# A change to a kernel

A Trainium2 kernel in Tile for eight cores. Each change is traced through the code before it is run; then its result is given, and at the end why.

## The inputs

From the reference program:

~~~python
kernel_name = 'mk_hybrid_d1_jaxref_r8_6378d1'
~~~

The reference program's inputs, by name, type and shape, before any split over the cores:

~~~text
L0_attn_a_x: bfloat16 [2, 1024, 512]
L0_attn_a_bv_q: bfloat16 [4, 128]
L0_attn_a_bv_k: bfloat16 [4, 128]
L0_attn_a_bv_v: bfloat16 [4, 128]
L0_attn_b_Wqkv: bfloat16 [512, 544]
L0_attn_b_Wo: bfloat16 [512, 512]
L0_ffn_weight: bfloat16 [512, 512]
L0_ffn_bias: bfloat16 [512]
L0_ffn_gate_w: bfloat16 [8, 512]
L0_ffn_in_channel_scale: bfloat16 [8, 512]
L0_ffn_out_channel_scale: bfloat16 [8, 512]
~~~

## The kernel

This version passes the check below.

~~~python
import numpy as np
import ml_dtypes
import concourse.bass as bass
from concourse import mybir
BF = mybir.dt.bfloat16
F32 = mybir.dt.float32
I32 = mybir.dt.int32
AF = mybir.ActivationFunctionType
OP = mybir.AluOpType
AX = mybir.AxisListType
EPS = 1e-5
NEG = -1e30
QLIM2 = 225.0
KLIM2 = 16.0
GROUPS = [list(range(8))]
def input_shard_spec():
    return {"L0_attn_a_x": ("core_a", None, None)}
def _tables():
    bf = ml_dtypes.bfloat16
    own = np.zeros((8, 128, 800), np.float32)
    for pid in range(8):
        j = pid % 4
        for ii in range(32):
            own[pid, 4 * ii + j, ii] = 1.0
        for r in range(32):
            for p in range(128):
                jj, ii = p // 32, p % 32
                if 4 * ii + jj > 4 * r + j:
                    for g in range(4):
                        own[pid, 32 * g + r, 32 + p] = NEG
                if p > 4 * r + j:
                    own[pid, r, 160 + p] = NEG
        kk = np.arange(512)
        kpos = 128 * (kk // 128) + 4 * (kk % 32) + (kk % 128) // 32
        qpos = 4 * np.arange(128) + j
        own[pid, :, 288:800] = np.where(kpos[None, :] > qpos[:, None], NEG, 0.0)
    com = np.zeros((128, 260 + 1024 + 2048 + 1024), np.float32)
    com[:, 0:128] = np.eye(128)
    rr = np.zeros((128, 4, 32))
    for p in range(128):
        rr[p, :, p % 32] = 1.0
    com[:, 128:256] = rr.reshape(128, 128)
    for p in range(128):
        if p % 32 < 16:
            com[p, 256 + p // 32] = 1.0
    kc = np.zeros((128, 8, 128))
    qc = np.zeros((128, 2, 8, 128))
    sm = np.zeros((128, 8, 128))
    slopes = np.array([2.0 ** (-0.25 * (h + 1)) for h in range(32)], np.float64).astype(np.float32)
    hi = slopes.astype(bf).astype(np.float32)
    lo = (slopes - hi).astype(bf).astype(np.float32)
    p = np.arange(128)
    klo = 4 * (p % 32) + p // 32
    for g in range(4):
        b = 32 * g + 16
        for kb in range(8):
            kc[b + 0, kb] = 128 * kb
            kc[b + 1, kb] = 128 * kb
            kc[b + 2, kb] = klo
            kc[b + 3, kb] = klo
            kc[b + 4, kb] = 1.0
            kc[b + 5, kb] = 1.0
        for m in range(8):
            h = 4 * m + g
            qc[b + 0, :, m] = hi[h]
            qc[b + 1, :, m] = lo[h]
            qc[b + 2, :, m] = hi[h]
            qc[b + 3, :, m] = lo[h]
            for hf in range(2):
                qc[b + 4, hf, m] = -slopes[h] * 4 * (128 * hf + np.arange(128))
            sm[h, m, b + 5] = 1.0
    com[:, 260:1284] = kc.reshape(128, 1024)
    com[:, 1284:3332] = qc.reshape(128, 2048)
    com[:, 3332:4356] = sm.reshape(128, 1024)
    return own.astype(bf), com.astype(bf)
def kernel(tc, ins, outs):
    nc = tc.nc
    own_np, com_np = _tables()
    own_d = nc.inline_tensor(own_np, name="own_tab")
    com_d = nc.inline_tensor(com_np, name="com_tab")
    idf_np = np.zeros((128, 130), np.float32)
    idf_np[:, 0:128] = np.eye(128)
    idf_np[:, 128] = (np.arange(128) % 32) < 16
    idf_np[:, 129] = 0.25 * idf_np[:, 128]
    idf_d = nc.inline_tensor(idf_np, name="idf_tab")
    x_in = ins["L0_attn_a_x"]
    with tc.sbuf_pool(name="sb", bufs=1) as sb, tc.sbuf_pool(name="wk", bufs=2) as wk, tc.sbuf_pool(
        name="pp", bufs=6
    ) as pp, tc.psum_pool(name="psc", bufs=2) as psc, tc.psum_pool(name="pav", bufs=2) as pav, tc.psum_pool(
        name="pgen", bufs=2
    ) as pgen:
        pidg = nc.gpsimd.partition_id()
        own = sb.tile([128, 800], BF, name="own")
        nc.gpsimd.dma_start(out=own[:], in_=own_d[bass.ds(pidg, 1)].squeeze(0))
        RG = {}
        x = sb.tile([128, 8, 512], BF, name="x")
        com = sb.tile([128, 4356], BF, name="com")
        xr = x_in[0].rearrange("(n p) d -> p n d", p=128)
        nc.sync.dma_start(out=x[:, 0:1], in_=xr[:, 0:1])
        nc.scalar.dma_start(out=x[:, 1:2], in_=xr[:, 1:2])
        nc.sync.dma_start(out=x[:, 2:4], in_=xr[:, 2:4])
        nc.scalar.dma_start(out=com[:, 0:260], in_=com_d[:, 0:260])
        idf = sb.tile([128, 130], F32, name="idf")
        bvr = sb.tile([4, 3, 128], BF, name="bvr")
        for i, k in enumerate("qkv"):
            nc.sync.dma_start(out=bvr[:, i], in_=ins["L0_attn_a_bv_" + k][:, :])
        nc.scalar.dma_start(out=idf[:], in_=idf_d[:, :])
        gwr = sb.tile([8, 512], BF, name="gwr")
        nc.sync.dma_start(out=gwr[:], in_=ins["L0_ffn_gate_w"][:, :])
        nc.sync.dma_start(out=x[:, 4:6], in_=xr[:, 4:6])
        nc.sync.dma_start(out=x[:, 6:8], in_=xr[:, 6:8])
        wraw = sb.tile([128, 4, 512], BF, name="wraw")
        nc.sync.dma_start(out=wraw[:], in_=ins["L0_ffn_weight"][:, :].rearrange("(n p) d -> p n d", p=128))
        wqr = sb.tile([128, 4, 544], BF, name="wqr")
        nc.sync.dma_start(out=wqr[:], in_=ins["L0_attn_b_Wqkv"][:, :].rearrange("(n p) d -> p n d", p=128))
        bir = sb.tile([4, 128], BF, name="bir")
        nc.sync.dma_start(out=bir[:], in_=ins["L0_ffn_bias"][:].rearrange("(b p) -> b p", b=4))
        ics = sb.tile([8, 512], BF, name="ics")
        nc.sync.dma_start(out=ics[:], in_=ins["L0_ffn_in_channel_scale"][:, :])
        ocs = sb.tile([8, 512], BF, name="ocs")
        nc.sync.dma_start(out=ocs[:], in_=ins["L0_ffn_out_channel_scale"][:, :])
        nc.sync.dma_start(out=com[:, 260:4356], in_=com_d[:, 260:4356])
        wo = sb.tile([128, 4, 512], BF, name="wo")
        nc.sync.dma_start(out=wo[:], in_=ins["L0_attn_b_Wo"][:, :].rearrange("(n p) c -> p n c", p=128))
        bib = sb.tile([128, 512], BF, name="bib")
        nc.sync.dma_start(out=bib[:], in_=ins["L0_ffn_bias"][:].partition_broadcast(128))
        ident = com[:, 0:128]
        RM = com[:, 128:256].rearrange("p (a b) -> p a b", a=4)
        gsel = com[:, 256:260]
        KC = com[:, 260:1284].rearrange("p (k c) -> p k c", k=8)
        QC = com[:, 1284:3332].rearrange("p (f m q) -> p f m q", f=2, m=8)
        SELM = com[0:32, 3332:4356].rearrange("p (m c) -> p m c", m=8)
        SEL = own[:, 0:32]
        LB = own[:, 32:160]
        LA = own[:, 160:288]
        MASKN = own[:, 288:800]
        nhalf = sb.tile([128, 8], F32, name="nhalf")
        nc.gpsimd.memset(nhalf[:], -0.5)
        onesb = sb.tile([128, 128], BF, name="onesb")
        nc.vector.memset(onesb[:], 1.0)
        ones512 = sb.tile([128, 128], BF, name="ones512")
        nc.vector.memset(ones512[:], 1.0 / 512.0)
        onesf = sb.tile([128, 1], F32, name="onesf")
        nc.vector.memset(onesf[:], 1.0)
        wqp = sb.tile([128, 4, 32, 32], BF, name="wqp")
        wkv = sb.tile([128, 4, 4, 32], BF, name="wkv")
        kvc = sb.tile([128, 4, 32], BF, name="kvc")
        rmask = idf[:, 128:129]
        kmask = idf[:, 129:130]
        VA = sb.tile([128, 8, 32], BF, name="VA")
        nc.gpsimd.memset(VA[:], 1.0)
        wz = sb.tile([128, 512], BF, name="wz")
        nc.vector.memset(wz[:], 0.0)
        scratch = pav.tile([128, 512], F32, name="scratch", tag="av")
        early = [True]
        tail = [False, 0]
        wn = [0]
        fm = [False]
        def warm(n, src):
            if n == 0:
                return
            to = scratch if early[0] else pav.tile([128, 512], F32, name="wt", tag="av") if tail[0] else gen([128, 512], name="wt")
            for _ in range(n):
                nc.tensor.matmul(to[:, 0 : src.shape[1]], lhsT=wz[:, 0:128], rhs=src, start=True, stop=True)
        def gen(shape, dt=F32, name="g"):
            tail[1] += 1
            if tail[0] and tail[1] % 2:
                return psc.tile(shape, dt, name=name, tag="sc")
            return pgen.tile(shape, dt, name=name, tag="gen")
        xn = sb.tile([128, 8, 512], BF, name="xn")
        kT = sb.tile([128, 4, 8, 128], BF, name="kT")
        qT = sb.tile([128, 4, 2, 128], BF, name="qT")
        xqT = sb.tile([128, 4, 2, 128], BF, name="xqT")
        ab = sb.tile([4, 3], F32, name="ab")
        bsg = sb.tile([4, 3, 128], F32, name="bsg")
        cT = sb.tile([128, 3, 4], F32, name="cT")
        tiny = sb.tile([4, 1], F32, name="tiny")
        nc.vector.memset(tiny[:], 1.2e-38)
        al4 = sb.tile([4, 3, 4], F32, name="al4")
        def binds():
            nc.scalar.activation(bsg[:], bvr[:], AF.Sign, bias=tiny[:])
            junk = sb.tile([4, 128], F32, name="junk")
            for i in range(3):
                nc.scalar.activation(junk[:], bvr[:, i], AF.Abs, scale=1.0 / 128.0, accum_out=ab[:, i : i + 1])
            for i in range(3):
                nc.gpsimd.tensor_scalar(al4[:, i], idf[0:4, 0:4], ab[:, i : i + 1], 0.0, op0=OP.mult, op1=OP.add)
            yield
            pt = gen([128, 3, 4])
            for i in range(3):
                nc.tensor.matmul(pt[:, i], lhsT=bsg[:, i], rhs=al4[:, i], start=True, stop=True)
            nc.vector.tensor_copy(cT[:], pt[:])
            nc.vector.tensor_tensor(cT[:, 0], cT[:, 0], cT[:, 1], op=OP.mult)
            nc.vector.tensor_scalar(cT[:, 2], cT[:, 2], 0.5, None, op0=OP.mult)
            yield
        SC = 4.0 * 128 ** (-0.5) / 2.0
        def ln0(hf):
            st = []
            for t2 in range(0, 4, 2):
                bs = wk.tile([128, 2, 6], F32, name="bs")
                mv = wk.tile([128, 2, 2], F32, name="mv")
                for t in range(2):
                    nc.vector.bn_stats(bs[:, t], x[:, 4 * hf + t2 + t])
                for t in range(2):
                    nc.vector.bn_aggr(mv[:, t], bs[:, t])
                ve = wk.tile([128, 2], F32, name="ve0")
                nc.vector.tensor_scalar(ve[:], mv[:, :, 1], EPS, None, op0=OP.add)
                r = wk.tile([128, 2], F32, name="r0")
                nc.gpsimd.tensor_tensor(r[:], ve[:], nhalf[:, 0:2], op=OP.pow)
                st.append((mv, r))
                yield
            for t2 in range(0, 4, 2):
                mv, r = st[t2 // 2]
                kb = 4 * hf + t2
                nm = wk.tile([128, 2], F32, name="nm0")
                nc.vector.scalar_tensor_tensor(nm[:], mv[:, :, 0], -1.0, r[:], op0=OP.mult, op1=OP.mult)
                for t in range(2):
                    nc.vector.tensor_scalar(xn[:, kb + t], x[:, kb + t], r[:, t : t + 1], nm[:, t : t + 1], op0=OP.mult, op1=OP.add)
                yield
                pk = psc.tile([128, 2, 4, 128], BF, name="pk", tag="sc")
                for t in range(2):
                    for h in range(4):
                        nc.tensor.transpose(pk[:, t, h], xn[:, kb + t, 128 * h : 128 * h + 128], ident)
                if hf == 0:
                    warm(2, xn[:, kb + 1])
                yield
                kv2 = kT[:, :, kb : kb + 2].rearrange("p h t c -> p t h c")
                nc.scalar.copy(kv2, pk[:])
                yield
        def attnA(hf, res):
            for h in range(4):
                eng, jj = nc.vector, RG["jv"]
                own_cols = kT[:, h, 4 * hf : 4 * hf + 4].rearrange("p t (i f) -> p t i f", f=4)[:, :, :, bass.ds(jj, 1)].squeeze(3)
                eng.tensor_scalar(
                    qT[:, h, hf].rearrange("p (t i) -> p t i", t=4), own_cols, cT[:, 0, h : h + 1], 0.0, op0=OP.mult, op1=OP.add
                )
            acc = pav.tile([128, 4, 128], F32, name="acc", tag="av")
            nkb = 4 * hf + 4
            first = [True]
            prev = None
            def sums(info, P):
                for z in range(2):
                    kb, q0, n = info[z]
                    for h in range(4):
                        vh = xn[:, kb, 128 * h : 128 * h + 128]
                        nc.tensor.matmul(acc[:, h, q0:128], lhsT=vh, rhs=onesb[:, 0:n], start=first[0], stop=False, skip_group_check=True)
                        first[0] = False
                        nc.tensor.matmul(acc[:, h, q0:128], lhsT=vh, rhs=P[:, z, h * n : h * n + n], start=False, stop=(kb == nkb - 1), skip_group_check=True)
            yield
            for kb2 in range(0, nkb, 2):
                ps = psc.tile([128, 2, 512], F32, name="psA", tag="sc")
                P = pp.tile([128, 2, 512], BF, name="PA", tag="P")
                info = []
                for z in range(2):
                    kb = kb2 + z
                    q0 = max(0, 32 * (kb - 4 * hf))
                    n = 128 - q0
                    diag = kb >= 4 * hf
                    pv = ps[:, z, 0 : 4 * n].rearrange("p (h q) -> p h q", h=4)
                    for h in range(4):
                        nc.tensor.matmul(pv[:, h], lhsT=kT[:, h, kb], rhs=qT[:, h, hf, q0:128], start=(h == 0), stop=False, skip_group_check=True)
                    if diag:
                        nc.tensor.matmul(pv[:, :, 0:32], lhsT=LA, rhs=RM, start=False, stop=True, skip_group_check=True)
                    info.append((kb, q0, n))
                if info[0][2] == info[1][2]:
                    nc.scalar.activation(P[:], ps[:], AF.Tanh, scale=SC)
                else:
                    for z in range(2):
                        w = 4 * info[z][2]
                        nc.scalar.activation(P[:, z, 0:w], ps[:, z, 0:w], AF.Tanh, scale=SC)
                if prev is not None:
                    sums(*prev)
                prev = (info, P)
                if kb2 == 0:
                    pr = gen([128, 4, 4, 32])
                    for t in range(4):
                        for h in range(4):
                            nc.tensor.matmul(pr[:, h, t], lhsT=x[:, 4 * hf + t, 128 * h : 128 * h + 128], rhs=SEL, start=(t == 0 and h == 0), stop=True, skip_group_check=True)
                    nc.scalar.copy(xqT[:, :, hf], pr[:].rearrange("p h t i -> p h (t i)"))
                yield
            sums(*prev)
            yield
            x1 = res
            for h in range(4):
                nc.vector.scalar_tensor_tensor(x1[:, h, hf], acc[:, h], cT[:, 2, h : h + 1], xqT[:, h, hf], op0=OP.mult, op1=OP.add)
            yield
        wbT = sb.tile([128, 4, 512], BF, name="wbT")
        gw1 = sb.tile([128, 4, 8], BF, name="gw1")
        biT = sb.tile([128, 4], F32, name="biT")
        wm = sb.tile([128, 544], BF, name="wm")
        def prep_gate():
            gs = sb.tile([8, 1], F32, name="gs")
            gwc = sb.tile([8, 512], BF, name="gwc")
            nc.scalar.activation(gwc[:], gwr[:], AF.Copy, scale=-1.0 / 512.0, accum_out=gs[:])
            nc.scalar.activation(gwc[:], gwr[:], AF.Identity, bias=gs[:])
            yield
            pg = gen([128, 5, 8], BF)
            for b in range(4):
                nc.tensor.transpose(pg[:, b], gwc[:, 128 * b : 128 * b + 128], ident[0:8, 0:8])
            nc.tensor.transpose(pg[:, 4, 0:4], bir[:], ident[0:4, 0:4])
            nc.vector.tensor_copy(gw1[:], pg[:, 0:4])
            nc.vector.tensor_copy(biT[:], pg[:, 4, 0:4])
            yield
        def prep_w():
            for hb in range(4):
                pw = gen([128, 4, 128], BF)
                for ob in range(4):
                    nc.tensor.transpose(pw[:, ob], wraw[:, ob, 128 * hb : 128 * hb + 128], ident)
                nc.scalar.activation(wbT[:, hb], pw[:].rearrange("p a b -> p (a b)"), AF.Sign)
                if hb % 2 == 1:
                    yield
        def win(t, c0):
            return bass.AP(t.tensor, t.offset + c0, [list(t.ap[0]), [16, 16], [1, 32]])
        def prep_qkv():
            pm = gen([128, 512])
            pm2 = gen([128, 32])
            for b in range(4):
                nc.tensor.matmul(pm2[:], lhsT=ones512[:], rhs=wqr[:, b, 512:544], start=(b == 0), stop=(b == 3))
            for b in range(4):
                nc.tensor.matmul(pm[:], lhsT=ones512[:], rhs=wqr[:, b, 0:512], start=(b == 0), stop=(b == 3))
            nc.scalar.copy(wm[:, 512:544], pm2[:])
            nc.scalar.copy(wm[:, 0:512], pm[:])
            yield
            nc.gpsimd.tensor_tensor(kvc[:], wqr[:, :, 512:544], wm[:, 512:544].unsqueeze(1).to_broadcast([128, 4, 32]), op=OP.subtract)
            nc.gpsimd.tensor_copy(wkv[:], kvc[:].unsqueeze(2).to_broadcast([128, 4, 4, 32]))
            yield
        def prep_win(eng, mh, b):
            eng.tensor_tensor(wqp[:, b, 16 * mh : 16 * mh + 16], win(wqr[:, b], 256 * mh), win(wm[:], 256 * mh), op=OP.subtract)
        def ffn1(x1, x2, wn):
            f2 = lambda t: t.rearrange("p b f q -> p b (f q)")
            pm = gen([128, 256], name="pm2")
            for b in range(4):
                nc.tensor.matmul(pm[:], lhsT=ones512[:], rhs=f2(x1[:])[:, b], start=(b == 0), stop=(b == 3))
            pms = wk.tile([128, 256], BF, name="pms2")
            nc.scalar.copy(pms[:], pm[:])
            ss, r = stats2(x1, lambda b: gw1[:, b], 8, wn)
            yield
            mx = wk.tile([128, 2], F32, name="mx2")
            nc.vector.reduce_max(mx[:], ss[:, :, 2:10], axis=AX.X)
            sd = wk.tile([128, 2, 8], F32, name="sd2")
            nc.vector.tensor_tensor(sd[:], ss[:, :, 2:10], mx[:].unsqueeze(2).to_broadcast([128, 2, 8]), op=OP.subtract)
            e = wk.tile([128, 2, 8], F32, name="e2")
            sm = wk.tile([128, 2], F32, name="sm2")
            for f in range(2):
                nc.scalar.activation(e[:, f], sd[:, f], AF.Exp, scale=r[:, f : f + 1], accum_out=sm[:, f : f + 1])
            xc = wk.tile([128, 4, 256], BF, name="xc2")
            nc.vector.tensor_tensor(xc[:], f2(x1[:]), pms[:].unsqueeze(1).to_broadcast([128, 4, 256]), op=OP.subtract)
            yield
            rc = wk.tile([128, 2], F32, name="rc2")
            nc.vector.reciprocal(rc[:], sm[:])
            rr = wk.tile([128, 2], F32, name="rr2")
            nc.vector.tensor_tensor(rr[:], rc[:], r[:], op=OP.mult)
            rt = wk.tile([128, 2, 2, 8], BF, name="rt2")
            nc.vector.tensor_tensor(rt[:, 0], e[:], rc[:].unsqueeze(2).to_broadcast([128, 2, 8]), op=OP.mult)
            nc.vector.tensor_tensor(rt[:, 1], e[:], rr[:].unsqueeze(2).to_broadcast([128, 2, 8]), op=OP.mult)
            prt = gen([8, 2, 2, 128], BF, name="prt2")
            for z in range(2):
                for f in range(2):
                    nc.tensor.transpose(prt[:, z, f], rt[:, z, f], ident)
            rT = wk.tile([8, 2, 256], BF, name="rT2")
            nc.vector.tensor_copy(rT[:], prt[:].rearrange("p z f q -> p z (f q)"))
            yield
            xpb = wk.tile([128, 4, 256], BF, name="xpb2")
            for b in range(4):
                nc.gpsimd.tensor_scalar(xpb[:, b], f2(x1[:])[:, b], 1.0, biT[:, b : b + 1], op0=OP.mult, op1=OP.add)
            hT = wk.tile([128, 4, 256], BF, name="hT2")
            for b2 in range(0, 4, 2):
                pi = gen([128, 2, 256], name="pi2")
                for b in range(2):
                    nc.tensor.matmul(pi[:, b], lhsT=ics[:, 128 * (b2 + b) : 128 * (b2 + b) + 128], rhs=rT[:, 0], start=True, stop=True)
                nc.vector.tensor_tensor(hT[:, b2 : b2 + 2], xc[:, b2 : b2 + 2], pi[:], op=OP.mult)
            po = psc.tile([128, 4, 256], F32, name="po2", tag="sc")
            for b in range(4):
                nc.tensor.matmul(po[:, b], lhsT=ocs[:, 128 * b : 128 * b + 128], rhs=rT[:, 1], start=True, stop=True)
            osc = wk.tile([128, 4, 256], F32, name="osc2")
            nc.scalar.copy(osc[:], po[:])
            yield
            t = wk.tile([128, 4, 256], BF, name="t2")
            for o2 in range(0, 4, 2):
                pmn = gen([128, 2, 256], name="pmn2")
                for b in range(4):
                    for ob in range(2):
                        nc.tensor.matmul(pmn[:, ob], lhsT=wbT[:, b, 128 * (o2 + ob) : 128 * (o2 + ob) + 128], rhs=hT[:, b], start=(b == 0 and ob == 0), stop=(b == 3), skip_group_check=True)
                nc.vector.tensor_tensor(t[:, o2 : o2 + 2], pmn[:], osc[:, o2 : o2 + 2], op=OP.mult)
            for o2 in range(0, 4, 2):
                nc.vector.tensor_tensor(f2(x2[:])[:, o2 : o2 + 2], t[:, o2 : o2 + 2], xpb[:, o2 : o2 + 2], op=OP.add)
            yield
        def stats2(xT, cols, n, wn):
            st = gen([128, 2, 18], name="st2")
            for f in range(2):
                for b in range(4):
                    nc.tensor.matmul(st[:, f, 0:1], lhsT=xT[:, b, f], rhs=ones512[:, 0:1], start=(b == 0 and f == 0), stop=(b == 3), skip_group_check=True)
                for b in range(4):
                    nc.tensor.matmul(st[:, f, 2 : 2 + n], lhsT=xT[:, b, f], rhs=cols(b), start=False, stop=(b == 3), skip_group_check=True)
            sq = wk.tile([128, 4, 2, 128], BF, name="sq2")
            for f in range(2):
                nc.vector.tensor_tensor(sq[:, :, f], xT[:, :, f], xT[:, :, f], op=OP.mult)
                for b in range(4):
                    nc.tensor.matmul(st[:, f, 1:2], lhsT=sq[:, b, f], rhs=ones512[:, 0:1], start=False, stop=(b == 3), skip_group_check=True)
            warm(wn, sq[:, 0:2].rearrange("p a b c -> p (a b c)"))
            ss = wk.tile([128, 2, 18], F32, name="ss2")
            nc.vector.tensor_copy(ss[:, :, 0 : 2 + n], st[:, :, 0 : 2 + n])
            nv = wk.tile([128, 2, 2], F32, name="nv2")
            nc.vector.tensor_tensor(nv[:, 0], ss[:, :, 0], ss[:, :, 0], op=OP.mult)
            nc.vector.scalar_tensor_tensor(nv[:, 1], ss[:, :, 1], EPS, nv[:, 0], op0=OP.add, op1=OP.subtract)
            r = wk.tile([128, 2], F32, name="r2")
            nc.gpsimd.tensor_tensor(r[:], nv[:, 1], nhalf[:, 0:2], op=OP.pow)
            return ss, r
        def ffn2(xT, sq, res, wn):
            evict = nc.scalar.copy if wn else nc.vector.tensor_copy
            pm = gen([128, 128], name="pm")
            for b in range(4):
                nc.tensor.matmul(pm[:], lhsT=ones512[:], rhs=xT[:, b], start=(b == 0), stop=(b == 3))
            st = gen([128, 10], name="st")
            for b in range(4):
                nc.tensor.matmul(st[:, 0:1], lhsT=xT[:, b], rhs=ones512[:, 0:1], start=(b == 0), stop=(b == 3))
            for b in range(4):
                nc.tensor.matmul(st[:, 2:10], lhsT=xT[:, b], rhs=gw1[:, b], start=(b == 0), stop=(b == 3))
            for b in range(4):
                nc.tensor.matmul(st[:, 1:2], lhsT=sq[:, b], rhs=ones512[:, 0:1], start=(b == 0), stop=(b == 3))
            pms = wk.tile([128, 128], F32, name="pms")
            evict(pms[:], pm[:])
            nv = wk.tile([128, 2], F32, name="nv")
            nc.vector.tensor_scalar(nv[:, 0:1], st[:, 0:1], st[:, 0:1], None, op0=OP.mult)
            nc.vector.scalar_tensor_tensor(nv[:, 1:2], st[:, 1:2], EPS, nv[:, 0:1], op0=OP.add, op1=OP.subtract)
            ss = wk.tile([128, 10], F32, name="ss")
            nc.vector.tensor_copy(ss[:], st[:])
            r = wk.tile([128, 1], F32, name="r")
            nc.gpsimd.tensor_tensor(r[:], nv[:, 1:2], nhalf[:, 0:1], op=OP.pow)
            mx = wk.tile([128, 1], F32, name="mx")
            nc.vector.reduce_max(mx[:], ss[:, 2:10], axis=AX.X)
            sd = wk.tile([128, 8], F32, name="sd")
            nc.vector.tensor_scalar(sd[:], ss[:, 2:10], mx[:], None, op0=OP.subtract)
            warm(wn, wz[:])
            xc = wk.tile([128, 4, 128], BF, name="xc")
            nc.vector.tensor_tensor(xc[:], xT[:], pms[:].unsqueeze(1).to_broadcast([128, 4, 128]), op=OP.subtract)
            yield
            e = wk.tile([128, 8], F32, name="e")
            sm = wk.tile([128, 2], F32, name="sm")
            nc.scalar.activation(e[:], sd[:], AF.Exp, scale=r[:], accum_out=sm[:, 0:1])
            nc.vector.reciprocal(sm[:, 1:2], sm[:, 0:1])
            rt = wk.tile([128, 2, 8], BF, name="rt")
            nc.vector.tensor_scalar(rt[:, 0], e[:], sm[:, 1:2], None, op0=OP.mult)
            nc.vector.tensor_scalar(rt[:, 1], e[:], sm[:, 1:2], r[:], op0=OP.mult, op1=OP.mult)
            yield
            prt = gen([8, 2, 128], BF, name="prt")
            for z in range(2):
                nc.tensor.transpose(prt[:, z], rt[:, z], ident)
            rT = wk.tile([8, 2, 128], BF, name="rT")
            nc.vector.tensor_copy(rT[:], prt[:])
            px = gen([128, 4, 128], BF, name="px")
            for b in range(4):
                nc.tensor.transpose(px[:, b], xT[:, b], ident)
            if wn:
                warm(1, wz[:])
            yield
            hT = wk.tile([128, 4, 128], BF, name="hT")
            pis = [gen([128, 2, 128], name="pi") for _ in range(2)]
            for b in range(4):
                nc.tensor.matmul(pis[b // 2][:, b % 2], lhsT=ics[:, 128 * b : 128 * b + 128], rhs=rT[:, 0], start=True, stop=True)
            xpb = wk.tile([128, 512], BF, name="xpb")
            nc.vector.tensor_tensor(xpb[:], px[:].rearrange("p a b -> p (a b)"), bib[:], op=OP.add)
            for b2 in range(2):
                nc.vector.tensor_tensor(hT[:, 2 * b2 : 2 * b2 + 2], xc[:, 2 * b2 : 2 * b2 + 2], pis[b2][:], op=OP.mult)
            po = gen([128, 512], name="po")
            nc.tensor.matmul(po[:], lhsT=rT[:, 1], rhs=ocs[:], start=True, stop=True)
            osc = wk.tile([128, 512], F32, name="osc")
            evict(osc[:], po[:])
            yield
            x4 = wk.tile([128, 512], BF, name="x4")
            t = wk.tile([128, 512], BF, name="t")
            for c in range(2):
                cs = slice(256 * c, 256 * c + 256)
                pmn = gen([128, 256], name="pmn")
                for b in range(4):
                    nc.tensor.matmul(pmn[:], lhsT=hT[:, b], rhs=wbT[:, b, cs], start=(b == 0), stop=(b == 3))
                nc.vector.tensor_tensor(t[:, cs], pmn[:], osc[:, cs], op=OP.mult)
                nc.vector.tensor_tensor(x4[:, cs], t[:, cs], xpb[:, cs], op=OP.add)
                if c == 0:
                    yield
            res.append(x4)
            yield
        QT = sb.tile([128, 2, 8, 128], BF, name="QT")
        KV = sb.tile([128, 258], BF, name="KV")
        EV = sb.tile([128, 8, 258], BF, name="EV")
        KU = sb.tile([128, 8, 128], BF, name="KU")
        KM = x[:].rearrange("p (g a) (k c) -> p g a k c", a=2, c=128)
        VT = sb.tile([32, 8, 128], BF, name="VT")
        vv = sb.tile([128, 2], F32, name="vv")
        vs = sb.tile([128, 2], F32, name="vs")
        flag = [sb.tile([1, 1], I32, name=f"flag{i}") for i in range(2)]
        def qkv(x2, wn):
            f2 = lambda t: t.rearrange("p b f q -> p b (f q)")
            pkv = gen([128, 256], name="pkv")
            for b in range(4):
                nc.tensor.matmul(pkv[:], lhsT=wkv[:, b].rearrange("p g c -> p (g c)"), rhs=f2(x2[:])[:, b], start=(b == 0), stop=(b == 3))
            pks = wk.tile([128, 256], F32, name="pks")
            nc.scalar.copy(pks[:], pkv[:])
            ss, r = stats2(x2, lambda b: kvc[:, b, 0:16], 16, wn)
            yield
            pqs = []
            for hf in range(2):
                pq = psc.tile([128, 8, 128], F32, name="pq", tag="sc")
                for m in range(8):
                    if m == 6 and hf == 0:
                        prb = gen([128, 2, 128], name="prb")
                        for f in range(2):
                            nc.tensor.matmul(prb[:, f], lhsT=r[:, f : f + 1].to_broadcast([128, 128]), rhs=idf[:, 0:128], start=True, stop=True)
                    for b in range(4):
                        w = wqp[:, b, 4 * m : 4 * m + 4].rearrange("p g c -> p (g c)")
                        nc.tensor.matmul(pq[:, m], lhsT=w, rhs=x2[:, b, hf], start=(b == 0), stop=(b == 3))
                pqs.append(pq)
            rb = wk.tile([128, 2, 2, 128], F32, name="rb")
            nc.scalar.copy(rb[:, 0], prb[:])
            nc.scalar.activation(rb[:, 1], prb[:], AF.Copy, scale=rmask)
            kn = wk.tile([128, 2, 16], F32, name="kn")
            nc.vector.scalar_tensor_tensor(kn[:], ss[:, :, 2:18], 0.25, r[:].unsqueeze(2).to_broadcast([128, 2, 16]), op0=OP.mult, op1=OP.mult)
            k2 = wk.tile([128, 2, 16], F32, name="k2")
            nc.vector.tensor_tensor(k2[:], kn[:], kn[:], op=OP.mult)
            ks = wk.tile([128, 2], F32, name="ks")
            nc.vector.reduce_sum(ks[:], k2[:], axis=AX.X)
            nc.vector.tensor_copy(KV[:, 256:258], ks[:])
            nc.vector.tensor_tensor(KV[:, 0:256], pks[:], rb[:, 0].rearrange("p f q -> p (f q)"), op=OP.mult)
            with tc.collective(replica_groups=GROUPS, shared_outs=[EV[:]], sems=1) as cc:
                (recv,) = cc.sems
                inc = cc.remote_dma_broadcast_einops(EV[:], KV[:], remote_sem=recv, repeat="R p f -> S p R f")
                cc.wait_inc(recv, inc, acquire=[EV[:]])
            yield
            q2s = [sb.tile([128, 8, 128], BF, name=f"q2{f}") for f in range(2)]
            q1 = sb.tile([128, 8, 128], F32, name="q1")
            def qt(hf):
                q2 = q2s[hf]
                pq = q1 if hf else pqs[0]
                for mh in range(2):
                    ms = slice(4 * mh, 4 * mh + 4)
                    nc.vector.tensor_tensor(QT[:, hf, ms], pq[:, ms], rb[:, 1, hf].unsqueeze(1).to_broadcast([128, 4, 128]), op=OP.mult)
                    if hf == 0:
                        nc.vector.tensor_tensor(QT[:, hf, ms], QT[:, hf, ms], QC[:, hf, ms], op=OP.add)
                        nc.scalar.activation(q2[:, ms], QT[:, hf, ms], AF.Square)
                        nc.scalar.copy(q1[:, ms], pqs[1][:, ms])
                if hf:
                    nc.vector.tensor_tensor(QT[:, hf], QT[:, hf], QC[:, hf], op=OP.add)
                    nc.vector.tensor_tensor(q2[:], QT[:, hf], QT[:, hf], op=OP.mult)
            def norms(hf):
                pn = gen([128, 8, 4], name="pn")
                for m in range(8):
                    nc.tensor.matmul(pn[:, m], lhsT=q2s[hf][:, m], rhs=gsel, start=(m == 0), stop=True, skip_group_check=True)
                qm = wk.tile([128, 1], F32, name="qm")
                nc.vector.reduce_max(qm[:], pn[:].rearrange("p a b -> p (a b)"), axis=AX.X)
                nc.vector.tensor_scalar(vv[:, hf : hf + 1], qm[:], QLIM2, None, op0=OP.is_gt)
            km = wk.tile([128, 1], F32, name="km")
            def judge(hf):
                nc.vector.tensor_scalar(vs[:, hf : hf + 1], km[:], KLIM2, vv[:, hf : hf + 1], op0=OP.is_gt, op1=OP.add)
                pf = gen([1, 1], name="pf")
                nc.tensor.matmul(pf[:], lhsT=onesf[:], rhs=vs[:, hf : hf + 1], start=True, stop=True)
                return pf
            qt(0)
            warm(4, wz[:])
            norms(0)
            warm(3, wz[:])
            yield
            src = EV[:, bass.ds(RG["b4v"], 4), 0:256].rearrange("p j (k i) -> p k j i", k=8)
            def ku(k):
                nc.vector.scalar_tensor_tensor(
                    KU[:, k].rearrange("p (j i) -> p j i", j=4), src[:, k], kmask, KC[:, k].rearrange("p (j i) -> p j i", j=4), op0=OP.mult, op1=OP.add
                )
            nc.vector.reduce_max(km[:], EV[:, :, 256:258], axis=AX.XY)
            pf = judge(0)
            ku(0)
            nc.vector.tensor_copy(flag[0][:], pf[:])
            srcv = EV[0:32, bass.ds(RG["b4a"], 4), 0:256].rearrange("p j (k i) -> p k j i", k=8)
            for z in range(2):
                nc.scalar.copy(VT[:, 4 * z : 4 * z + 4].rearrange("p k (j i) -> p k j i", j=4), srcv[:, 4 * z : 4 * z + 4])
            warm(4, wz[:])
            yield
            ku(1)
            ku(2)
            ku(3)
            for k4 in range(0, 8, 4):
                if k4:
                    for k in range(4, 8):
                        ku(k)
                for g in range(4):
                    nc.sync.dma_start(out=KM[32 * g : 32 * g + 32, g, k4 // 4], in_=KU[32 * g : 32 * g + 32, k4 : k4 + 4])
            pv = gen([128, 8, 32], BF, name="pv")
            for k in range(8):
                nc.tensor.transpose(pv[:, k], VT[:, k], ident[0:32, 0:32])
            nc.vector.tensor_copy(VA[:, :, 0:16], pv[:, :, 16:32])
            yield
            qt(1)
            yield
            norms(1)
            yield
            nc.vector.tensor_copy(flag[1][:], judge(1)[:])
            yield
        def guard(hf):
            fv = nc.values_load(flag[hf][0:1, 0:1], engines=[mybir.EngineType.PE, mybir.EngineType.DVE], min_val=0, max_val=256)
            with tc.If(fv > 0):
                mx = wk.tile([128, 32, 2], F32, name="mxn")
                for c in range(hf + 1):
                    for h in range(32):
                        m, g = h // 4, h % 4
                        rows = slice(32 * g, 32 * g + 32)
                        pt = gen([128, 1, 512], name="pt")
                        nc.tensor.matmul(
                            pt[:, 0], lhsT=QT[rows, hf, m], rhs=KU[rows, 4 * c : 4 * c + 4].rearrange("p k q -> p (k q)"), start=True, stop=True
                        )
                        if c == hf:
                            sm = wk.tile([128, 512], F32, name="smn")
                            nc.vector.tensor_tensor(sm[:], pt[:, 0], MASKN, op=OP.add)
                            nc.vector.reduce_max(mx[:, h, c : c + 1], sm[:], axis=AX.X)
                        else:
                            nc.vector.reduce_max(mx[:, h, c : c + 1], pt[:, 0], axis=AX.X)
                if hf == 1:
                    nc.vector.tensor_tensor(mx[:, :, 0], mx[:, :, 0], mx[:, :, 1], op=OP.max)
                nm = wk.tile([128, 32], BF, name="nmn")
                nc.vector.tensor_scalar(nm[:], mx[:, :, 0], -1.0, None, op0=OP.mult)
                ptn = gen([32, 128], BF, name="ptn")
                nc.tensor.transpose(ptn[:], nm[:], ident)
                nmT = wk.tile([32, 128], BF, name="nmT")
                nc.vector.tensor_copy(nmT[:], ptn[:])
                for mh in range(2):
                    pmx = gen([128, 4, 128], name="pmx")
                    for m in range(4):
                        nc.tensor.matmul(pmx[:, m], lhsT=SELM[:, 4 * mh + m], rhs=nmT[:], start=True, stop=True)
                    ms = slice(4 * mh, 4 * mh + 4)
                    nc.vector.tensor_tensor(QT[:, hf, ms], QT[:, hf, ms], pmx[:], op=OP.add)
        def attnB(hf, res):
            av = [pav.tile([128, 4, 128], F32, name=f"av{u}", tag="av") for u in range(2)]
            last_kb = 4 * hf + 3
            items = []
            for kb in range(4 * hf + 4):
                q0 = max(0, 32 * (kb - 4 * hf))
                items += [(kb, q0, m0, m1) for m0, m1 in ([(0, 4), (4, 8)] if q0 < 64 else [(0, 8)])]
            def scores(it, Ps, gps):
                kb, q0, m0, m1 = it
                n = 128 - q0
                w = (m1 - m0) * n
                diag = kb >= 4 * hf
                for gp in gps:
                    full = fm[0] and (gp == 0 or kb >= 4 * hf + 2)
                    ps = psc.tile([128, 2, 512], F32, name="psB", tag="sc")
                    for z in range(2):
                        rows = slice(0, 128) if full else slice(64 * gp + 32 * z, 64 * gp + 32 * z + 32)
                        kl = KM[:, 2 * gp + z, kb // 4, kb % 4] if full else KU[rows, kb]
                        nc.tensor.matmul(
                            ps[:, z, 0:w].rearrange("p (m q) -> p m q", q=n), lhsT=kl, rhs=QT[rows, hf, m0:m1, q0:128], start=True, stop=not diag, skip_group_check=True
                        )
                    if diag:
                        for z in range(2):
                            rows = slice(0, 128) if full else slice(64 * gp + 32 * z, 64 * gp + 32 * z + 32)
                            for ma in range(m0, m1, 4):
                                pv = ps[:, z, 0:w].rearrange("p (m q) -> p m q", q=n)[:, ma - m0 : ma - m0 + 4, 0:32]
                                nc.tensor.matmul(pv, lhsT=LB[rows], rhs=RM[rows], start=False, stop=True, skip_group_check=True)
                    P = pp.tile([128, 2, 512], BF, name="PB", tag="P")
                    nc.scalar.activation(P[:, :, 0:w], ps[:, :, 0:w], AF.Exp)
                    Ps.append(P)
            def values(it, Ps):
                kb, q0, m0, m1 = it
                n = 128 - q0
                for ma in range(m0, m1, 4):
                    for g in range(4):
                        nc.tensor.matmul(
                            av[ma // 4][32 * g : 32 * g + 32, :, q0:128],
                            lhsT=VA[:, kb],
                            rhs=Ps[g // 2][:, g % 2, (ma - m0) * n : (ma - m0 + 4) * n].rearrange("p (m q) -> p m q", q=n),
                            start=(kb == 0),
                            stop=(kb == last_kb),
                            skip_group_check=True,
                        )
            prev = None
            for it in items:
                Ps = []
                scores(it, Ps, (0,))
                warm(wn[0], wz[:])
                yield
                scores(it, Ps, (1,))
                if prev is not None:
                    values(*prev)
                prev = (it, Ps)
            yield
            if hf:
                res.append([wk.tile([128, 4, 128], BF, name=f"ar{mh}") for mh in range(2)])
                nc.vector.tensor_copy(res[-1][0][:, :, 0:96], av[0][:, :, 0:96])
                nc.scalar.copy(res[-1][1][:, :, 0:96], av[1][:, :, 0:96])
            values(*prev)
            res.append(av)
            yield
        def post(av, x2, res, mid):
            if mid:
                ars = [wk.tile([128, 4, 128], BF, name=f"ar{mh}") for mh in range(2)]
                for mh in range(2):
                    nc.vector.tensor_copy(ars[mh][:], av[0][mh][:])
            else:
                ars = av[0]
                nc.vector.tensor_copy(ars[0][:, :, 96:128], av[1][0][:, :, 96:128])
                nc.scalar.copy(ars[1][:, :, 96:128], av[1][1][:, :, 96:128])
            yield
            rec = wk.tile([128, 8, 4], F32, name="rec")
            at = wk.tile([128, 8, 4, 16], BF, name="at")
            pTs = [gen([128, 4, 4, 32], BF, name="pT") for mh in range(2)]
            for mh in range(2):
                for m in range(4):
                    nc.tensor.transpose(pTs[mh][:, m].rearrange("p a b -> p (a b)"), ars[mh][:, m], ident)
                ms = slice(4 * mh, 4 * mh + 4)
                nc.vector.reciprocal(rec[:, ms], pTs[mh][:, :, :, 16])
            for mh in range(2):
                pT = pTs[mh]
                ms = slice(4 * mh, 4 * mh + 4)
                nc.vector.tensor_tensor(at[:, ms], pT[:, :, :, 0:16], rec[:, ms].unsqueeze(3).to_broadcast([128, 4, 4, 16]), op=OP.mult)
            if not mid:
                warm(3, wz[:])
            yield
            aT = wk.tile([128, 4, 128], BF, name="aT")
            for b2 in range(0, 4, 2):
                pa = gen([128, 2, 128], BF, name="pa")
                for b in range(2):
                    nc.tensor.transpose(pa[:, b], at[:, 2 * (b2 + b) : 2 * (b2 + b) + 2].rearrange("p a b c -> p (a b c)"), ident)
                nc.vector.tensor_copy(aT[:, b2 : b2 + 2], pa[:])
            if not mid:
                warm(2, wz[:])
            yield
            x3 = wk.tile([128, 4, 128], BF, name="x3")
            sq = wk.tile([128, 4, 128], BF, name="sq")
            for o2 in range(0, 4, 2):
                px = gen([128, 2, 128], name="pxo")
                for ob in range(2):
                    for b in range(4):
                        nc.tensor.matmul(px[:, ob], lhsT=wo[:, b, 128 * (o2 + ob) : 128 * (o2 + ob) + 128], rhs=aT[:, b], start=(b == 0), stop=(b == 3))
                nc.vector.tensor_tensor(x3[:, o2 : o2 + 2], x2[:, o2 : o2 + 2], px[:], op=OP.add)
                nc.vector.tensor_tensor(sq[:, o2 : o2 + 2], x3[:, o2 : o2 + 2], x3[:, o2 : o2 + 2], op=OP.mult)
                if o2 == 0:
                    yield
            res.append((x3, sq))
            yield
        EO = [[sb.tile([128, 8, 256], BF, name=f"EO{i}{c}") for c in range(2)] for i in range(2)]
        def ship(hf, xo):
            o = outs[0][:, :, :].rearrange("b (h i j) d -> h i b j d", h=2, j=4)
            with tc.collective(replica_groups=GROUPS, shared_outs=[EO[hf][0][:], EO[hf][1][:]], sems=2) as cc:
                incs = [
                    cc.remote_dma_broadcast_einops(EO[hf][c][:], xo[:, 256 * c : 256 * c + 256], remote_sem=cc.sems[c], repeat="R p f -> S p R f")
                    for c in range(2)
                ]
                for c in range(2):
                    cc.wait_inc(cc.sems[c], incs[c], acquire=[EO[hf][c][:]])
            for c in range(2):
                for b in range(2):
                    (nc.sync if b == 0 or hf == 0 else nc.scalar).dma_start(
                        out=o[hf, :, b, :, 256 * c : 256 * c + 256], in_=EO[hf][c][:, 4 * b : 4 * b + 4]
                    )
        def main():
            def go(g, n=1000):
                for _ in range(n):
                    if next(g, 0) == 0:
                        return
            R = {k: [] for k in ("ava", "avb", "x3a", "x3b", "x4a", "x4b")}
            x1 = sb.tile([128, 4, 2, 128], BF, name="x1")
            x2 = sb.tile([128, 4, 2, 128], BF, name="x2")
            pidv = nc.vector.partition_id()
            RG["b4v"] = nc.vector.snap((pidv // 4) * 4)
            RG["jv"] = nc.vector.snap(pidv % 4)
            pida = nc.scalar.partition_id()
            RG["b4a"] = nc.scalar.snap((pida // 4) * 4)
            warm(16, wz[:])
            l0, l1, bi, pg = ln0(0), ln0(1), binds(), prep_gate()
            pw, pq = prep_w(), prep_qkv()
            go(l0, 2)
            go(bi, 1)
            go(l0)
            go(l1, 1)
            warm(4, wz[:])
            go(pg, 1)
            go(bi)
            a0 = attnA(0, x1)
            go(a0, 1)
            go(l1, 1)
            warm(4, kT[:, 0, 0:4].rearrange("p a b -> p (a b)"))
            go(a0, 1)
            go(l1, 1)
            go(a0, 1)
            go(l1, 1)
            go(l1, 1)
            go(a0, 1)
            go(l1)
            go(a0)
            a1 = attnA(1, x1)
            go(pq, 1)
            go(pg)
            go(pw, 1)
            go(a1, 1)
            warm(2, kT[:, 0, 4:8].rearrange("p a b -> p (a b)"))
            go(pq)
            for b in range(3):
                prep_win(nc.gpsimd, 0, b)
            for b in range(4):
                prep_win(nc.vector, 1, b)
            go(a1, 2)
            go(pw)
            go(a1)
            for a in range(2):
                nc.sync.dma_start(out=KM[:, :, a].rearrange("p g k c -> p g (k c)"), in_=wz[:].unsqueeze(1).to_broadcast([128, 4, 512]))
            f = ffn1(x1, x2, 8)
            go(f, 2)
            prep_win(nc.gpsimd, 0, 3)
            warm(3, wz[:])
            go(f, 1)
            warm(1, wz[:])
            go(f)
            q = qkv(x2, 0)
            go(q, 4)
            guard(0)
            early[0] = False
            wn[0] = 2
            b0 = attnB(0, R["ava"])
            go(b0, 1)
            go(q, 1)
            go(b0, 1)
            go(q, 1)
            wn[0] = 0
            fm[0] = True
            go(b0, 1)
            go(b0, 1)
            go(q, 1)
            go(b0, 1)
            go(q)
            go(b0, 1)
            guard(1)
            go(b0, 1)
            b1 = attnB(1, R["avb"])
            go(b1, 1)
            go(b0)
            p0 = post(R["ava"], x2[:, :, 0], R["x3a"], True)
            go(p0, 1)
            go(b1, 1)
            for ful in (False, True, False, False):
                go(p0, 1)
                fm[0] = ful
                go(b1, 1)
            f2 = ffn2(*R["x3a"][0], R["x4a"], 0)
            for ful in (True, True, True, False, False, False):
                go(f2, 1)
                fm[0] = ful
                go(b1, 1)
            fm[0] = True
            go(f2)
            ship(0, R["x4a"][0])
            go(b1)
            tail[0] = True
            go(post(R["avb"], x2[:, :, 1], R["x3b"], False))
            go(ffn2(*R["x3b"][0], R["x4b"], 4))
            ship(1, R["x4b"][0])
        E = mybir.EngineType
        with tc.manual_schedule(engines={E.PE, E.DVE, E.Activation, E.Pool}):
            main()
~~~

## The check

Each version is built for the chip and then run in the instruction-level simulator with its race detector on. The run must end, and the outputs must be finite and agree with the reference within bounds. A version can fail by a data race, a semaphore race, a deadlock, NaN or inf, wrong values, a read of memory that it has not written, or a refusal by the build. The simulator fills memory that was never written with NaN and refuses most reads of bytes that still belong to an earlier tile. Tile gives a tile its slot at its first write; tiles of one tag take their slots in the order in which the code first writes them, while other ready work may be reordered; a deadlock over slots is found when the kernel is built.

## Change 1, to the kernel above

~~~diff
--- before.py
+++ after.py
@@ -594,7 +594,7 @@
             yield
         def guard(hf):
             fv = nc.values_load(flag[hf][0:1, 0:1], engines=[mybir.EngineType.PE, mybir.EngineType.DVE], min_val=0, max_val=256)
-            with tc.If(fv > 0):
+            with tc.If(fv > -1):
                 mx = wk.tile([128, 32, 2], F32, name="mxn")
                 for c in range(hf + 1):
                     for h in range(32):
~~~

### Trace

1. The only hunk alters `with tc.If(fv > 0):` to `with tc.If(fv > -1):` in `guard`. It touches the branch on the register loaded from `flag[hf]`. The body reads QT, KU, MASKN and SELM, writes QT, and uses the `gen` PSUM tag (2 slots) and `wk` tiles mxn, smn, nmn and nmT. No shape, pool or static instruction in the body changes.

2. When is the branch taken? `values_load(..., min_val=0, max_val=256)` gives fv in 0..256. `fv` counts flagged partitions: `judge` sums `vs` through `onesf`, and `vs` is a sum of two 0/1 comparisons, so 0 to 256. The condition fv > 0 is taken only if some norm exceeds QLIM2 or KLIM2. With -1, even fv = 0 takes it, if the compare is signed. The printed lines do not show how the compare is lowered. Read as signed, the body runs for both hf = 0 and hf = 1 on every core.

3. Does running the body change the result in principle? For hf = 0, c = 0, each head h makes `pt` = QT[rows, 0, m] against KU[rows, 0:4], a [128, 512] fp32 tile, one 2 KiB bank. MASKN is added, and the row maximum goes to `mx[:, h, 0]`. Its negative is rounded to bf16, transposed, and moved by SELM to row b+5 = 32g+21, where `kc[b + 5, kb] = 1.0`. So each score of one query and head is shifted by one constant. `rec` divides by the sum in column 16 of VA, so the shift cancels. With complete inputs, the mathematics stands.

4. Are PSUM and the engines legal in the body? Head 0 uses rows 0-31, head 1 rows 32-63, in successive `gen` slots. Head 2 reuses head 0's slot only after the DVE read of that tile releases it, so two row tiles do not write one bank at once. The VectorE adds take one PSUM input each (`pt[:, 0]`, `pmx[:]`) with the other in SBUF, which the Trainium skill's PSUM page permits. Values are loaded for PE and DVE, and the body uses only those. This closes.

5. Are all operands written before `guard(0)`? The call order is `q = qkv(x2, 0)`, `go(q, 4)`, `guard(0)`. Each `next` runs to one yield; a yield gives None, and None == 0 is false, so exactly four segments run.
Segment 1 ends after `stats2`.
Segment 2 ends after the `tc.collective` block.
Segment 3 ends after `qt(0)`, `norms(0)` and `warm(3, wz[:])`.
Segment 4 holds `judge(0)`, `ku(0)`, the flag[0] copy, the VT copies and `warm(4, wz[:])`, then yields.

6. What does KU hold at that point? `ku(k)` writes `KU[:, k]`, and only `ku(0)` has been issued. `ku(1)`, `ku(2)` and `ku(3)` open segment 5, issued by the `go(q, 1)` after `go(b0, 1)`, which comes after `guard(0)`. KU is `sb.tile([128, 8, 128], BF, name="KU")` in a pool with bufs=1 under its own tag, with no memset printed. So the bytes of KU[:, 1:4] have no writer yet.

7. Can a dependency rescue it? The later ku(1..3) are writes after the guard's read in program order, so tracking orders them behind the read, not before it. `main` also runs under `tc.manual_schedule` for PE and DVE, and the If is a discrete block.

8. Follow the first trip: h = 0, rows 0..31, rhs is `KU[rows, 0:4]` as 512 columns. Columns 0..127 are written; 128..511 never were and hold the simulator's NaN fill. pt[:, 128:512] becomes NaN, and `+ MASKN` does not remove it. Without a stop at the read, NaN can reach the masked sum `sm`. The matmul's read is met first.

9. `guard(1)`: it follows `go(q)`, which exhausts the generator, so ku(1..7), qt(1) and flag[1] are written; KU is complete for c = 0 and 1. Its row 21 add is harmless as in step 3. Nothing further fails there.

10. Weighing: the fault is certain on every schedule once the branch is taken: the first guard matmul reads three unwritten key blocks of KU. Its description is a read of never-written memory; the same fault might be reported as NaN on the way. A compare treating -1 as unsigned would leave the body skipped, a lesser possibility. The forecast is a failure by the unwritten read.

Verdict before the run: it reads memory that it has not written, or goes out of bounds (chance of passing: 8 in 100).

### Result

The version read memory that it had not written, or went out of bounds.

~~~text
concourse.bass_interp.WorkerFailure: Worker process crashed during simulation: 1 (exit code 1), 2 (exit code 1), 4 (exit code 1), 5 (exit code 1), 6 (exit code 1), 7 (exit code 1), 8 (exit code 1)
Worker 1 raised RuntimeError: Attempt to read data for sbuf tensor KU_180 (id: 44) accessed memory that's partially uninitialized
(The other workers' errors are in this exception's `raised`, and on stderr.)
~~~

## Trying a fix

Steps 6 and 8 found this fault. Worker 1's `KU_180` (id 44) is the tile `KU`; "partially uninitialized" fits one written key block of the four in `KU[rows, 0:4]`. Blocks 1 to 3 can be written before the fourth yield, which releases `guard(0)`.

~~~diff
--- before.py
+++ after.py
@@ -572,8 +572,8 @@
                 nc.scalar.copy(VT[:, 4 * z : 4 * z + 4].rearrange("p k (j i) -> p k j i", j=4), srcv[:, 4 * z : 4 * z + 4])
             warm(4, wz[:])
-            yield
             ku(1)
             ku(2)
             ku(3)
+            yield
             for k4 in range(0, 8, 4):
                 if k4:
~~~

All four key blocks now have writers ahead of `guard(0)`, and the key copies to `KM` still follow them. `guard(1)` already had all eight blocks. No tile or byte is added. The remaining risk is the body that now runs: its If block with PE and DVE waits, its two `gen` slots, and the bf16 shift, which cancels in the softmax. None shows a second fault in the code, so a pass is likely. Chance of passing: 86 in 100.

The patched version passed the check.

The pass confirms that the three missing key blocks were the only hole the check met; the patched version was not run on a chip. The patch cures the fault: the blocks are written before either guard reads them, and both guard bodies are still entered. It gives up the place of three VectorE writes behind the first segment of `attnB(0)`. Directly after `ku(0)` would be another place for them.

## Why change 1 failed

The rule is the stated check on unwritten memory: every byte that a plain matmul reads needs an earlier writer.

Before the change only the branch protected these lines. The same late writes and wide read stand in the kernel printed at the top; `fv > 0` must have been false at its `guard(0)` on the checked inputs. A nonzero flag there would meet the same hole (not run). A chip could be harmed (not run): the scores made from whatever bytes SBUF holds there go into the row maximum and so can reach QT, and a large one can ruin the exponentials.

The trace in hindsight. The forecast was right. Steps 5, 6 and 8 hold. Step 2's phrase that `fv` counts flagged partitions is loose: `vs` adds two flags per partition, so a partition over both limits counts twice. Step 6 decided it, on the segment count in step 5. Steps 2 and 10 rested on how the compare is lowered, which is not printed; the result settles that the body was entered. It also settles step 8's doubt: the read itself was refused before any NaN could travel. Step 9's claim that `guard(1)` holds no further fault gains support from the patched version, which still enters both guards and passed.

To carry over. When a condition is widened so that a branch runs where it was skipped before, count the generator steps issued before it and check that every block the branch reads has been written by then.
